# Tail of the expert loop and the final combine: earlier finish of the last pairs, new order of row loads, weighing and output stores, with one batch split by tile

A Trainium2 kernel in raw Bass, reviewed for correctness before it was run.

## The reference

~~~python
import numpy as np
import jax
import jax.numpy as jnp
def _softmax(x, axis=-1):
    return jax.nn.softmax(x, axis=axis)
def _gelu(x):
    return jax.nn.gelu(x, approximate=True)
def _silu(x):
    return jax.nn.silu(x)
def _sigmoid(x):
    return jax.nn.sigmoid(x)
def _layernorm(x, axis=-1, eps=1e-05):
    m = jnp.mean(x, axis=axis, keepdims=True)
    v = jnp.var(x, axis=axis, keepdims=True)
    return (x - m) / jnp.sqrt(v + eps)
def _scatter_add(tgt, idx, src, axis=0):
    return tgt.at[idx].add(src)
def _segment_sum(src, seg, n):
    return jax.ops.segment_sum(src, seg, n)
kernel_name = 'mk_macaron_d1_jaxref_r8_c78214'
def setup_inputs(seed: int=0):
    np.random.seed(seed)
    _w = jnp.asarray
    def _L0_attn_setup():
        import jax, jax.numpy as jnp
        import numpy as np
        import math
        DIM = 128
        NUM_HEADS = 8
        HEAD_DIM = DIM // NUM_HEADS // 2
        DEPTH = 6
        LAMBDA_INIT = 0.8 - 0.6 * math.exp(-0.3 * DEPTH)
        EPS = 1e-05
        key = jax.random.key(seed)
        ks = jax.random.split(key, 10)
        B, S = (2, 256)
        x = jax.random.normal(ks[0], (B, S, DIM), dtype=jnp.float32)
        sc = DIM ** (-0.5)
        Wq = jax.random.normal(ks[1], (DIM, DIM), dtype=jnp.float32) * sc
        Wk = jax.random.normal(ks[2], (DIM, DIM), dtype=jnp.float32) * sc
        Wv = jax.random.normal(ks[3], (DIM, DIM), dtype=jnp.float32) * sc
        Wo = jax.random.normal(ks[4], (DIM, DIM), dtype=jnp.float32) * sc
        lq1 = jax.random.normal(ks[5], (HEAD_DIM,), dtype=jnp.float32) * 0.1
        lk1 = jax.random.normal(ks[6], (HEAD_DIM,), dtype=jnp.float32) * 0.1
        lq2 = jax.random.normal(ks[7], (HEAD_DIM,), dtype=jnp.float32) * 0.1
        lk2 = jax.random.normal(ks[8], (HEAD_DIM,), dtype=jnp.float32) * 0.1
        return {'x': x, 'Wq': Wq, 'Wk': Wk, 'Wv': Wv, 'Wo': Wo, 'lq1': lq1, 'lk1': lk1, 'lq2': lq2, 'lk2': lk2}
    _L0_attn_in = _L0_attn_setup()
    def _L0_ffn_setup():
        import jax, jax.numpy as jnp
        import numpy as np
        E = 8
        K = 2
        D = 128
        F = 512
        EPS = 1e-05
        def _layernorm(h, g, b):
            mu = h.mean(axis=-1, keepdims=True)
            var = ((h - mu) ** 2).mean(axis=-1, keepdims=True)
            return (h - mu) * jax.lax.rsqrt(var + EPS) * g[:, None, :] + b[:, None, :]
        key = jax.random.key(seed)
        ks = jax.random.split(key, 8)
        B, S = (2, 256)
        x = jax.random.normal(ks[0], (B, S, D), dtype=jnp.float32)
        Wr = jax.random.normal(ks[1], (D, E), dtype=jnp.float32) / np.sqrt(D)
        br = jnp.zeros((E,), dtype=jnp.float32)
        W1 = jax.random.normal(ks[2], (E, D, F), dtype=jnp.float32) / np.sqrt(D)
        b1 = jnp.zeros((E, F), dtype=jnp.float32)
        g1 = jnp.ones((E, F), dtype=jnp.float32)
        be1 = jnp.zeros((E, F), dtype=jnp.float32)
        W2 = jax.random.normal(ks[3], (E, F, D), dtype=jnp.float32) / np.sqrt(F)
        b2 = jnp.zeros((E, D), dtype=jnp.float32)
        g2 = jnp.ones((E, D), dtype=jnp.float32)
        be2 = jnp.zeros((E, D), dtype=jnp.float32)
        return {'x': x, 'Wr': Wr, 'br': br, 'W1': W1, 'b1': b1, 'g1': g1, 'be1': be1, 'W2': W2, 'b2': b2, 'g2': g2, 'be2': be2}
    _L0_ffn_in = _L0_ffn_setup()
    _d = {'L0_attn_x': _L0_attn_in['x'], 'L0_attn_Wq': _L0_attn_in['Wq'], 'L0_attn_Wk': _L0_attn_in['Wk'], 'L0_attn_Wv': _L0_attn_in['Wv'], 'L0_attn_Wo': _L0_attn_in['Wo'], 'L0_attn_lq1': _L0_attn_in['lq1'], 'L0_attn_lk1': _L0_attn_in['lk1'], 'L0_attn_lq2': _L0_attn_in['lq2'], 'L0_attn_lk2': _L0_attn_in['lk2'], 'L0_ffn_Wr': _L0_ffn_in['Wr'], 'L0_ffn_br': _L0_ffn_in['br'], 'L0_ffn_W1': _L0_ffn_in['W1'], 'L0_ffn_b1': _L0_ffn_in['b1'], 'L0_ffn_g1': _L0_ffn_in['g1'], 'L0_ffn_be1': _L0_ffn_in['be1'], 'L0_ffn_W2': _L0_ffn_in['W2'], 'L0_ffn_b2': _L0_ffn_in['b2'], 'L0_ffn_g2': _L0_ffn_in['g2'], 'L0_ffn_be2': _L0_ffn_in['be2']}
    _x0 = _d['L0_attn_x']
    _d['L0_attn_x'] = jax.random.normal(jax.random.fold_in(jax.random.key(seed), 1), (8, 256, 128), dtype=_x0.dtype)
    del _x0
    return _d
def reference(L0_attn_x, L0_attn_Wq, L0_attn_Wk, L0_attn_Wv, L0_attn_Wo, L0_attn_lq1, L0_attn_lk1, L0_attn_lq2, L0_attn_lk2, L0_ffn_Wr, L0_ffn_br, L0_ffn_W1, L0_ffn_b1, L0_ffn_g1, L0_ffn_be1, L0_ffn_W2, L0_ffn_b2, L0_ffn_g2, L0_ffn_be2):
    def _L0_attn_ref(x, Wq, Wk, Wv, Wo, lq1, lk1, lq2, lk2):
        import jax, jax.numpy as jnp
        import numpy as np
        import math
        DIM = 128
        NUM_HEADS = 8
        HEAD_DIM = DIM // NUM_HEADS // 2
        DEPTH = 6
        LAMBDA_INIT = 0.8 - 0.6 * math.exp(-0.3 * DEPTH)
        EPS = 1e-05
        B, S, D = x.shape
        H, hd = (NUM_HEADS, HEAD_DIM)
        scaling = hd ** (-0.5)
        q = (x @ Wq.T).reshape(B, S, 2 * H, hd).transpose(0, 2, 1, 3) * scaling
        k = (x @ Wk.T).reshape(B, S, 2 * H, hd).transpose(0, 2, 1, 3)
        v = (x @ Wv.T).reshape(B, S, H, 2 * hd).transpose(0, 2, 1, 3)
        scores = jnp.einsum('bhqd,bhkd->bhqk', q, k)
        scores = jnp.nan_to_num(scores)
        causal = jnp.triu(jnp.full((S, S), -jnp.inf, dtype=scores.dtype), 1)
        attn = jax.nn.softmax(scores + causal, axis=-1)
        lam1 = jnp.exp(jnp.sum(lq1 * lk1))
        lam2 = jnp.exp(jnp.sum(lq2 * lk2))
        lam = lam1 - lam2 + LAMBDA_INIT
        attn = attn.reshape(B, H, 2, S, S)
        w = attn[:, :, 0] - lam * attn[:, :, 1]
        o = jnp.einsum('bhqk,bhkd->bhqd', w, v)
        o = o * jax.lax.rsqrt(jnp.mean(o * o, axis=-1, keepdims=True) + EPS)
        o = o * (1.0 - LAMBDA_INIT)
        o = o.transpose(0, 2, 1, 3).reshape(B, S, H * 2 * hd)
        return o @ Wo.T
    def _L0_ffn_ref(x, Wr, br, W1, b1, g1, be1, W2, b2, g2, be2):
        import jax, jax.numpy as jnp
        import numpy as np
        E = 8
        K = 2
        D = 128
        F = 512
        EPS = 1e-05
        def _layernorm(h, g, b):
            mu = h.mean(axis=-1, keepdims=True)
            var = ((h - mu) ** 2).mean(axis=-1, keepdims=True)
            return (h - mu) * jax.lax.rsqrt(var + EPS) * g[:, None, :] + b[:, None, :]
        B, S, _ = x.shape
        xt = x.reshape(-1, D)
        logits = xt @ Wr + br
        p = jax.nn.softmax(logits, axis=-1)
        probs, idx = jax.lax.top_k(p, K)
        probs = probs / probs.sum(axis=-1, keepdims=True)
        h = jnp.einsum('td,edf->etf', xt, W1) + b1[:, None, :]
        h = _layernorm(jax.nn.relu(h), g1, be1)
        y = jnp.einsum('etf,efd->etd', h, W2) + b2[:, None, :]
        y = _layernorm(jax.nn.relu(y), g2, be2)
        gate = (jax.nn.one_hot(idx, E, dtype=x.dtype) * probs[..., None]).sum(axis=1)
        out = jnp.einsum('te,etd->td', gate, y)
        return out.reshape(B, S, D)
    x = L0_attn_x
    x = x + 0.5 * _L0_ffn_ref(_layernorm(x, axis=-1), L0_ffn_Wr, L0_ffn_br, L0_ffn_W1, L0_ffn_b1, L0_ffn_g1, L0_ffn_be1, L0_ffn_W2, L0_ffn_b2, L0_ffn_g2, L0_ffn_be2)
    x = x + _L0_attn_ref(_layernorm(x, axis=-1), L0_attn_Wq, L0_attn_Wk, L0_attn_Wv, L0_attn_Wo, L0_attn_lq1, L0_attn_lk1, L0_attn_lq2, L0_attn_lk2)
    x = x + 0.5 * _L0_ffn_ref(_layernorm(x, axis=-1), L0_ffn_Wr, L0_ffn_br, L0_ffn_W1, L0_ffn_b1, L0_ffn_g1, L0_ffn_be1, L0_ffn_W2, L0_ffn_b2, L0_ffn_g2, L0_ffn_be2)
    return x
_drawn_inputs = setup_inputs
def setup_inputs(seed=0):
    import zlib
    import numpy as np
    out = dict(_drawn_inputs(seed))
    spreads = {'L0_ffn_br': (0.0, 0.1),
     'L0_ffn_b1': (0.0, 0.1),
     'L0_ffn_g1': (1.0, 0.2),
     'L0_ffn_be1': (0.0, 0.1),
     'L0_ffn_b2': (0.0, 0.1),
     'L0_ffn_g2': (1.0, 0.2),
     'L0_ffn_be2': (0.0, 0.1)}
    factors = {'L0_attn_lq1': 3.871, 'L0_attn_lk1': 3.058}
    for name, (base, spread) in spreads.items():
        noise = np.random.default_rng([zlib.crc32(name.encode()), seed]).standard_normal(out[name].shape)
        drawn = base * np.exp(spread * noise) if base else spread * noise
        out[name] = jnp.asarray(drawn.astype(out[name].dtype))
    for name, factor in factors.items():
        out[name] = (out[name] * factor).astype(out[name].dtype)
    return out
~~~

## The kernel before

This version passed the check below.

Parts that the change does not touch are left out, as marked.

~~~python
from contextlib import ExitStack
import math
import concourse.bass as bass
from concourse import mybir
F32 = mybir.dt.float32
BF16 = mybir.dt.bfloat16
I32 = mybir.dt.int32
U32 = mybir.dt.uint32
ALU = mybir.AluOpType
ACT = mybir.ActivationFunctionType
X = mybir.AxisListType.X
P = 128
BATCH, SEQ, DIM = 8, 256, 128
TOK = BATCH * SEQ
TT = TOK // P
NE, TOPK, FF = 8, 2, 512
FC = FF // P
SLOT_TILES = TOPK * TOK // P + NE - 1
PAIRS = (SLOT_TILES + 1) // 2
EPS = 1e-5
BIG = 3.0e38
HEADS, HD, SUB = 8, 8, 16
VD = DIM // HEADS
SLOTS, MAXSLOT = 8, 6
LAMBDA_INIT = 0.8 - 0.6 * math.exp(-0.3 * 6)
GUARD = 2.0 ** 60
A_STEPS, B_STEPS, D_STEPS = 8, 3, 5
PACK = 8
YBASE = TOPK * TT
YRING = 4
ROW = DIM + 1
LATE = PAIRS - 2
LATE_TILES = SLOT_TILES - 2 * LATE
HALF = TT // 2
NOWHERE = 16384.0
AHEAD = 6
TABLES = (0, 2 * AHEAD, SLOT_TILES)
def experts(eng, eid, n, count):
    v = eng.value_load(eid[0:1, bass.ds(n, 1)], min_val=0, max_val=NE ** PACK - 1)
    return [(v >> (3 * k)) & (NE - 1) for k in range(count)]
class Steps:
    def __init__(self, eng, sem, n=0):
        self.eng, self.sem, self.n = eng, sem, n
    def __call__(self, ins):
        self.begin(ins)
        self.settle()
    def begin(self, ins):
        ins.then_inc(self.sem, 1)
        self.n += 1
    def settle(self):
        self.eng.wait_ge(self.sem, self.n)
class LoopSteps:
# ... lines 53 to 67 left out
def build(nc, x, Wq, Wk, Wv, Wo, lq1, lk1, lq2, lk2, Wr, br, W1, b1, g1, be1, W2, b2, g2, be2, out, stages=("f1", "at", "f2")):
    with ExitStack() as ctx:
        def sb(name, shape, dt=F32):
            return ctx.enter_context(nc.sbuf_tensor(name, shape, dt))
        def sem(name):
            return ctx.enter_context(nc.semaphore(name))
        banks = ctx.enter_context(nc.psum_tensor("bank", [P, 8, 512], F32))
        bank = [banks[:, i, :] for i in range(8)]
        quad = banks[:, 3:7, :]
        xn_dram = nc.dram_tensor("xn_scratch", [TOK, DIM], F32).ap()
        y_dram = nc.dram_tensor("y_scratch", [YBASE + TOPK * TOK + 40 * P, DIM], F32).ap()
        xr_dram = nc.dram_tensor("xr_scratch", [NE * TOK + (NE - 1) * P, ROW], F32).ap()
        xs = sb("xs", [P, TT, DIM])
        row_buf = [sb(f"row_buf{i}", [P, HALF * TOPK * ROW]) for i in range(2)]
        xn = row_buf[0][:, 0:TT * DIM].rearrange("p (t d) -> p t d", d=DIM)
# ... lines 83 to 207 left out
        s_mask = sem("s_mask")
        s_out = sem("s_out")
        s_diag = sem("s_diag")
        ident16 = sb("ident16", [P, P], BF16)
# ... lines 212 to 241 left out
        diag8 = early[:, 0:TT * P].rearrange("p (t k e) -> p t k e", k=TOPK, e=P)
        yk_last = early[:, TT * P:].rearrange("p (t k e) -> p t k e", k=TOPK, e=P)
        prob = early[:].rearrange("p (g s e) -> p g s e", g=HEADS, s=2)
        rsum = sb("rsum", [P, 2, SUB])
# ... lines 246 to 254 left out
        A = {n: sem(f"at_{n}") for n in a_names}
# ... lines 256 to 260 left out
        common = ("mv sd xn xnTp xnTc lgp top gexp picked rankp slot eid "
                  "xg0 xg1 xg2 xg3 xTp xTc h relu bn mv1 sq1 hTp hTc A ya mv2 sq2 yz yf yst0 yst1 "
                  "dest yld0 yld1 pcomb comb lstep gsum gTp gTc be2 be2a")
        sems = {k: {n: sem(f"{k}_{n}") for n in f"{names[k]} {common}".split()} for k in stages if k != "at"}
        block = ctx.enter_context(nc.Block())
        N_IDENT, N_REP, N_EPS, N_MASK, N_CENTER, N_ROWS, NCONST = 1, 2, 3, 5, 6, 12, 16
        NMASK, NBIAS = 18, 10
        ROWS = 16 * 2 * TOPK
        EMPTIED = 16 + 16 * (NE + 1)
        def landed(b):
            return (b // 2 + b % 2) * ROWS
        def first_row(t, k):
            u = TOPK * t + k
            return sems["f1"][f"xg{u}"], 16 * len(range(u, SLOT_TILES, 4)) + 16
        def loads(b):
            ring = (sems["f2"]["yld0"], sems["f2"]["yld1"], sems["f1"]["dest"], s_ld_w2)
            return ring[b % 4], 16 * (b // 4 + 1) + (16 if b % 4 == 3 else 0)
        def moe_sync(sp, S, first):
# ... lines 279 to 282 left out
                for p in range(PAIRS):
                    k = min(2, SLOT_TILES - 2 * p)
                    sp.wait_ge(S["yf"], p + 1)
                    sp.dma_start(y_dram[late_row(p):late_row(p) + k * P, :].rearrange("(j p) d -> p j d", p=P), yo[:, p % 2, 0:k, :]
                                 ).then_inc(S[f"yst{p % 2}"], 16)
                    if p % 2 == 1 and p // 2 <= NE:
                        empty_rows(sp, sems["f2"], p // 2)
                return
            for d in range(BATCH - 2):
                second_copies(sp, S, d)
            for q in range(2):
                load_tiles(sp, S, q)
            sp.wait_ge(S["yst0"], 16 * PAIRS)
            sp.wait_ge(S["yst1"], 16 * (SLOT_TILES - PAIRS))
            rows_y = y_dram[YBASE:YBASE + TOPK * TOK, :].rearrange("(p a) d -> p a d", p=P)
            for b in LOAD_ORDER:
                loaded, full = loads(b)
                if b >= 4:
                    sp.wait_ge(loaded, full - 16)
                sp.dma_start(yk_last[:, 2 * b:2 * b + 2].rearrange("p t k d -> p (t k) d"), rows_y[:, 4 * b:4 * b + 4, :]).then_inc(loaded, 16)
            for b in STORE_ORDER:
                sp.wait_ge(S["comb"], COMBINED[b])
                sp.dma_start(out[b].rearrange("(u p) d -> p u d", p=P), xs[:, 2 * b:2 * b + 2, :]).then_inc(s_out, 16)
        def load_tiles(sp, S, q):
            a, b = TABLES[q], TABLES[q + 1]
            where = lambda n: sp.value_load(addr[0:1, n:n + 1], min_val=0, max_val=(NE * TT + NE - 2) * P)
            sp.wait_ge(S["slot"], q + 2)
            first = [where(n) for n in range(a, a + 4)]
            sp.wait_ge(*scattered(q))
            for n in range(a, b):
                p = n // 2
                v = first[n - a] if n < a + 4 else where(n)
                if p >= 2:
                    sp.wait_ge(S["xTp"], p - 1)
                    sp.wait_ge(S["dest"], p - 1)
                sp.dma_start(xgw[:, n % 4, :], xr_dram[bass.ds(v, P), :]).then_inc(S[f"xg{n % 4}"], 16)
        SCATTERED_BY = (0, 10, TT)
        def scattered(q):
# ... lines 321 to 357 left out
        def moe_gpsimd(pool, S, first):
            if not first:
                tiles = [range(min(2, SLOT_TILES - 2 * p)) for p in range(PAIRS)]
                def numbers(p):
                    for j in tiles[p]:
                        pool.wait_ge(S[f"xg{2 * (p % 2) + j}"], 16 * (p // 2 + 1))
                    for j in tiles[p]:
                        n = 2 * p + j
                        last = pool.tensor_scalar(dest_u[:, n:n + 1], xgw[:, n % 4, DIM:ROW], spare[:, n:n + 1], None, ALU.min)
                    last.then_inc(S["dest"], 1)
                def outgoing(p):
                    pool.wait_ge(S["dest"], p + 1)
                    pool.wait_ge(S["yf"], p + 1)
                    for j in tiles[p]:
                        pool.indirect_dma_start(out=y_dram, out_offset=bass.IndirectOffsetOnAxis(ap=dest_u[:, 2 * p + j:2 * p + j + 1], axis=0),
                                                in_=yo[:, p % 2, j, :], in_offset=None).then_inc(S[f"yst{p % 2}"], 16)
# ... lines 374 to 396 left out
            def gather(n, u):
                pool.indirect_dma_start(out=xg[:, u, :], out_offset=None, in_=xn_dram,
                                        in_offset=bass.IndirectOffsetOnAxis(ap=slot_u[:, n:n + 1], axis=0)
                                        ).then_inc(S[f"xg{u}"], 16)
            tiles = [range(min(2, SLOT_TILES - 2 * p)) for p in range(PAIRS)]
            for n in range(4):
                gather(n, n)
            for p in range(2, 4):
                pool.wait_ge(S["xTp"], p - 1)
                for j in tiles[p]:
                    gather(2 * p + j, 2 * (p % 2) + j)
            F = sems["f2"]
# ... lines 409 to 414 left out
            for p in range(PAIRS - 4):
                pool.wait_ge(S["xTp"], p + 3)
                for j in tiles[p + 4]:
                    gather(2 * p + 8 + j, 2 * (p % 2) + j)
            row_numbers(pool, 0).then_inc(F["base"], 1)
# ... lines 420 to 457 left out
        COUNTED = (4, BATCH - 1)
# ... lines 459 to 551 left out
        def pair_banks(S):
            return (bank[0], (1, 1)) if S is sems["f1"] else (bank[2], (3, 3))
        def y_bank(S, n, u):
            if S is sems["f1"]:
                return bank[(7, 3)[u]], 2
            if isinstance(n, int) and n < AHEAD - 1:
                return bank[7], 1
            return bank[(7, 1)[u]], 2
        def scalar_pair(act, S, first):
# ... lines 561 to 580 left out
            def sqrt2(m, u, k=2):
                act.wait_ge(S["mv2"], m + 1)
                act.activation(sd2[:, u, 0:k], mv2[:, u, 0:k, 1], ACT.Sqrt, bias=eps_c[:]).then_inc(S["sq2"], 1)
            def finish(m, u, k=2):
                act.wait_ge(S["yz"], m + 1)
                if not (isinstance(m, int) and m < 2):
# ... lines 587 to 589 left out
                last.then_inc(S["yf"], 1)
            return copy_xT, relu, copy_hT, sqrt1, sqrt2, finish
        def moe_scalar(act, S, first):
            if first:
# ... lines 594 to 615 left out
                scaled(1)
                act.wait_ge(S["top"], 1)
                act.activation(gden[:], mw[:], ACT.Exp).then_inc(S["gexp"], 1)
                act.wait_ge(A["lam"], 1)
                act.activation(lam_e[:], lam_s[:], ACT.Exp).then_inc(A["lame"], 1)
                act.activation(spad, eps_c[:], ACT.Sqrt)
                act.wait_ge(s_const, NCONST)
                own_rows(act, 0)
                hidden_weights_back(act, range(6, 8))
            def gates_turned():
                act.wait_ge(S["gTp"], 1)
                act.copy(gsT[:], gates_bank(first)).then_inc(S["gTc"], 1)
            if first:
                gates_turned()
            copy_xT, relu, copy_hT, sqrt1, sqrt2, finish = scalar_pair(act, S, first)
            def body(n, u, kx=2, kh=2, k=2, lag=2):
                copy_hT(n, u, k)
                if lag > 1:
                    finish(n - 2, u)
                if kx:
                    copy_xT(n + 2, u, kx)
                if kh:
                    relu(n + 1, 1 - u, kh)
                sqrt1(n, u, k)
                if lag:
                    sqrt2(n - 1, 1 - u)
            if first:
                copy_xT(0, 0)
                own_rows(act, 1)
                def own_b2(h):
                    act.wait_ge(s_b2m, h + 1)
                    act.copy(b2p[:, 512 * h:512 * h + 512], bank[6 + h][:]).then_inc(s_mixed, 1)
                own_b2(0)
                relu(0, 0)
                own_b2(1)
                copy_xT(1, 1)
                own_bias(act, 0, 4)
                body(0, 0, lag=0)
                own_bias(act, 4, 10)
                body(1, 1, lag=1)
                own_bias(act, 10, 16)
            with act.Fori(1 if first else AHEAD // 2, PAIRS // 2 - 2) as i:
                for u in range(2):
                    body(i * 2 + u, u)
            left = [min(2, max(0, SLOT_TILES - 2 * p)) for p in range(PAIRS + 2)]
            for n in range(PAIRS - 4, PAIRS):
                body(n, n % 2, kx=left[n + 2], kh=left[n + 1], k=left[n])
                if n >= LATE and first:
                    act.wait_ge(S["xnTp"], n - LATE + 5)
                    act.copy(late_oT[:, n - LATE].rearrange("p n e -> p (n e)"), bank[LATE_BANKS[n - LATE]][:, 0:LATE_TILES * P]
                             ).then_inc(S["xnTc"], 1)
            finish(PAIRS - 2, (PAIRS - 2) % 2, left[PAIRS - 2])
            sqrt2(PAIRS - 1, (PAIRS - 1) % 2, left[PAIRS - 1])
            finish(PAIRS - 1, (PAIRS - 1) % 2, left[PAIRS - 1])
            if not first:
                gates_turned()
                gate_diagonals(act, (4, 5, 12, 13))
        def turn_rows(pe, S, g, first):
            pe.wait_ge(S["xn"], 4 * g + 4)
            for j in range(4):
                last = pe.transpose(turn_bank(g)[:, j * P:(j + 1) * P], xn[:, 4 * g + j, :], ident[:])
            last.then_inc(S["xnTp"], 1)
        def logits(pe, S, g, first):
            pe.wait_ge(S["xnTc"], g + 1)
            for j in range(4):
                t = 4 * g + j
                last = pe.matmul(logit_bank(g // 2)[:, t * NE:(t + 1) * NE], turned_slot(g)[:, j, :], wrs[:], start=True, stop=True)
            last.then_inc(S["lgp"], 1)
        def tensor_pair(pe, S):
            x_at, h_at = pair_banks(S)
            def turn_x(m, i, u, k=2):
# ... lines 687 to 691 left out
                last.then_inc(S["xTp"], 1)
            def hidden(m, u, es):
                pe.wait_ge(S["xTc"], m + 1)
                if h_at[0] == h_at[1]:
                    if not (isinstance(m, int) and m == 0):
                        pe.wait_ge(S["relu"], m)
                elif not (isinstance(m, int) and m < 2):
                    pe.wait_ge(S["relu"], m - 1)
                for j, e in enumerate(es):
                    last = pe.matmul(bank[h_at[u] + j][:], xT[:, u, j, :], w1s[:, bass.ds(e * FF, FF)], start=True, stop=True)
                last.then_inc(S["h"], 1)
            def turn_h(n, u, k=2):
# ... lines 704 to 709 left out
                last.then_inc(S["hTp"], 1)
            def second(n, u, es):
                pe.wait_ge(S["hTc"], n + 1)
                o, ago = y_bank(S, n, u)
                if not (isinstance(n, int) and n < ago):
                    pe.wait_ge(S["ya"], n + 1 - ago)
                for j, e in enumerate(es):
                    for c in range(FC):
                        last = pe.matmul(o[:, j * DIM:(j + 1) * DIM], hT[:, u, j, c * P:(c + 1) * P],
# ... lines 719 to 721 left out
        def moe_tensor(pe, S, first):
# ... lines 723 to 725 left out
            if first:
# ... lines 727 to 742 left out
                pe.matmul(bank[3][:, 0:NE], before[:], picked[:, 0, :], start=True, stop=True)
                pe.matmul(bank[3][:, NE:TT * NE], before[:], picked[:, 1:TT, :], start=True, stop=False)
                for t in range(TT - 2, -1, -1):
                    w = TT - 1 - t
                    pe.matmul(bank[3][:, (t + 1) * NE:TT * NE].rearrange("p (a b) -> p a b", b=NE), ones16[:],
                              picked[:, t:t + 1, :].to_broadcast([P, w, NE]), start=False, stop=(t == 0),
                              skip_group_check=(t > 0))
                for t in range(TT):
# ... lines 751 to 769 left out
            turn_x, hidden, turn_h, second = tensor_pair(pe, S)
            def body(n, i, u, e, kx=2, kh=2, k=2):
                turn_h(n, u, k)
                if kx:
                    turn_x(n + 2, i + 1, u, kx)
                if kh:
                    hidden(n + 1, 1 - u, e[2:2 + kh])
                if first and isinstance(n, int) and n >= LATE:
                    late_turned(n - LATE)
# ... lines 779 to 839 left out
        LATE_BANKS = (2, 4)
        def late_products(pe, p):
            S = sems["f1"]
# ... lines 843 to 850 left out
        def row_stats(dve, S, a, b):
            for t in range(a, b):
                dve.bn_stats(stats[:, t, :], xs[:, t, :]).then_inc(sems["f1"]["lstep"], 1)
            for t in range(a, b):
                dve.wait_ge(sems["f1"]["lstep"], (0 if S is sems["f1"] else TT + 4 * PAIRS) + t + 1)
                dve.bn_aggr(mv[:, t, :], stats[:, t, :]).then_inc(S["mv"], 1)
        def row_norm(dve, S, step, a, b, n):
# ... lines 858 to 932 left out
        def late_norm(dve, S, step, d):
# ... lines 934 to 936 left out
            for t in range(a, b):
                dve.tensor_scalar(rows_of[1][:, t % HALF, :, 0:DIM], xs[:, t, None, :].to_broadcast([P, TOPK, DIM]), mv[:, t, 0:1],
                                  rstd[:, t:t + 1], ALU.subtract, ALU.mult).then_inc(S["xn"], 1)
        def first_routing(dve, S, step):
# ... lines 941 to 1003 left out
        def vector_pair(dve, S, steps):
            ls = steps(dve, S["lstep"])
            PER, BEFORE = 4, TT if S is sems["f1"] else 0
# ... lines 1007 to 1019 left out
            def y_scale(m, u, k=2):
                ls.start(m * PER + BEFORE)
                dve.wait_ge(S["sq1"], m + 1)
                ls.begin(dve.reciprocal(r1[:, u, 0:k], sd1[:, u, 0:k]))
            def y_sums(m, u, es):
                ls.settle()
                dve.wait_ge(S["A"], m + 1)
                for j, e in enumerate(es):
                    last = dve.scalar_tensor_tensor(yy[:, u, j, :], y_bank(S, m, u)[0][:, j * DIM:(j + 1) * DIM], r1[:, u, j:j + 1],
                                                    b2p[:, bass.ds(e * DIM, DIM)], ALU.mult, ALU.add)
                last.then_inc(S["ya"], 1)
            def y_stats(m, u, k):
# ... lines 1032 to 1039 left out
                last.then_inc(S["mv2"], 1)
            def y_norm(m, u, es):
                k = len(es)
                ls.start(m * PER + BEFORE, 3)
                dve.wait_ge(S["sq2"], m + 1)
                if not (isinstance(m, int) and m < 2):
                    dve.wait_ge(S["yf"], m - 1)
                ls.begin(dve.reciprocal(r2[:, u, 0:k], sd2[:, u, 0:k]))
                for j, e in enumerate(es):
                    last = dve.scalar_tensor_tensor(yz[:, u, j, :], yy[:, u, j, :], mv2[:, u, j, 0:1], g2b[:, bass.ds(e * DIM, DIM)],
                                                    ALU.subtract, ALU.mult)
                last.then_inc(S["yz"], 1)
            return stats1, moments1, y_scale, y_sums, y_stats, y_norm
        def expert_loop_vector(dve, S, step, first):
            stats1, moments1, y_scale, y_sums, y_stats, y_norm = vector_pair(dve, S, LoopSteps)
            def body(n, u, es=None, k=2, kh=2):
                if es is not None:
                    y_scale(n - 1, 1 - u, len(es))
                moments1(n, u, k)
                if es is not None:
                    y_sums(n - 1, 1 - u, es)
                    y_stats(n - 1, 1 - u, len(es))
                if kh:
                    stats1(n + 1, 1 - u, kh)
                if es is not None:
                    y_norm(n - 1, 1 - u, es)
            left = [min(2, max(0, SLOT_TILES - 2 * p)) for p in range(PAIRS + 2)]
            if first:
                stats1(0, 0)
                e = experts(dve, eid, 0, 2)
                body(0, 0)
                body(1, 1, e)
            with dve.Fori(1 if first else AHEAD // 2, PAIRS // 2 - 2) as i:
                e = experts(dve, eid, i * 4 - 2, 4)
                for u in range(2):
                    body(i * 2 + u, u, e[2 * u:2 * u + 2])
            e = experts(dve, eid, 2 * PAIRS - 10, 8)
            for n in range(PAIRS - 4, PAIRS):
                body(n, n % 2, e[2 * (n - PAIRS + 4):2 * (n - PAIRS + 4) + 2], k=left[n], kh=left[n + 1])
                if n == PAIRS - 3 and not first:
                    gate_pairs(dve, S, step)
            e = experts(dve, eid, SLOT_TILES - 1, 1)
            y_scale(PAIRS - 1, (PAIRS - 1) % 2, 1)
            y_sums(PAIRS - 1, (PAIRS - 1) % 2, e)
            y_stats(PAIRS - 1, (PAIRS - 1) % 2, 1)
            y_norm(PAIRS - 1, (PAIRS - 1) % 2, e)
            if not first:
                gate_sums(dve, S, step)
            for q in (1, 2, 3, 0) if first else (0, 2):
                dve.wait_ge(S["be2"], 5 if first and q == 0 else q + 1)
                x4 = xs[:, 4 * q:4 * q + 4, :]
                dve.tensor_tensor(x4, x4, bank[BE2_BANKS[q]][:].rearrange("p (t d) -> p t d", t=4), ALU.add).then_inc(S["be2a"], 1)
            if not first:
                gate_diagonals(dve, (6, 7, 14, 15))
        PE_BATCHES = (2, 3, 6, 7)
        COMBINED = (4, 8, 13, 13, 12, 17, 18, 18)
        LOAD_ORDER, STORE_ORDER = (0, 2, 1, 3, 4, 6, 5, 7), (0, 1, 4, 2, 3, 5, 6, 7)
        def diag_at(t):
            return t // 8 * 4 + t % 4
        def gates_bank(first):
            return bank[5 if first else 1][:, 0:P]
        def gate_diagonals(eng, tiles):
            eng.wait_ge(sems["f2"]["gsum"], 1)
            for t in tiles:
                for k in range(TOPK):
                    g = gate[:, k, t:t + 1]
                    if eng is nc.scalar:
                        last = eng.activation(diag8[:, diag_at(t), k, :], ident[:], ACT.Copy, scale=g)
                    else:
                        last = eng.tensor_scalar(diag8[:, diag_at(t), k, :], ident[:], g, None, ALU.mult)
            last.then_inc(s_diag, 1)
        def combine_tensor(pe, S):
            pe.wait_ge(s_diag, 2)
            for b in PE_BATCHES:
                pe.wait_ge(*loads(b))
                for t in (2 * b, 2 * b + 1):
                    for k in range(TOPK):
                        last = pe.matmul(bank[BE2_BANKS[t // 4]][:, (t % 4) * DIM:(t % 4 + 1) * DIM], diag8[:, diag_at(t), k, :], yk_last[:, t, k, :],
                                         start=False, stop=(k == TOPK - 1), skip_group_check=True)
                last.then_inc(S["pcomb"], 1)
        def combine_vector(dve, S):
            def weigh_rows(b, done):
                dve.wait_ge(*loads(b))
                for k in range(TOPK):
                    for t in (2 * b, 2 * b + 1):
                        if k:
                            dve.wait_ge(S["comb"], done + 1 + t % 2)
                        dve.scalar_tensor_tensor(xs[:, t, :], yk_last[:, t, k, :], gate[:, k, t:t + 1], xs[:, t, :], ALU.mult, ALU.add
                                                 ).then_inc(S["comb"], 1)
            def add_products(a, b, done):
                dve.wait_ge(S["pcomb"], done)
                x = xs[:, 2 * a:2 * b + 2, :]
                dve.tensor_tensor(x, x, bank[BE2_BANKS[a // 2]][:].rearrange("p (t d) -> p t d", d=DIM), ALU.add
                                  ).then_inc(S["comb"], 1)
            dve.wait_ge(S["be2a"], 2)
            weigh_rows(0, 0)
            weigh_rows(1, 4)
            weigh_rows(4, 8)
            add_products(2, 3, 2)
            weigh_rows(5, 13)
            add_products(6, 7, 4)
        def turns(eng, turn):
            for t in range(BATCH + 2):
                turn(t, t % 2)
        def stages_of(t):
            return [not isinstance(t, int) or 0 <= t - k < BATCH for k in range(4)]
        def att_gpsimd(pool, S):
            def rows(b, ks):
                if ks[0] == 0 and b >= 3:
                    pool.wait_ge(S[f"yld{b % 2}"], landed(b) - ROWS)
                if ks[0] == 0 and b >= YRING:
                    pool.wait_ge(S["comb"], b - YRING + 1)
                if ks[0] == 1:
                    pool.wait_ge(S[f"yld{b % 2}"], landed(b) - ROWS // 2)
                for k in ks:
                    for t in (2 * b, 2 * b + 1):
                        token_rows(b, t, k)
            def token_rows(b, t, k):
                c = k * TT + t
                if b == 0:
                    done, at = y_dram[0:(2 * LATE + 1) * P, :], first_at_row[:, 2 * k + t:2 * k + t + 1]
                else:
                    done, at = y_dram[0:(SLOT_TILES + 1) * P, :], posi[:, c:c + 1]
                pool.indirect_dma_start(out=yk4[:, t % (2 * YRING), k, :], out_offset=None, in_=done,
                                        in_offset=bass.IndirectOffsetOnAxis(ap=at, axis=0)
                                        ).then_inc(first_row(t, k)[0] if b == 0 else S[f"yld{b % 2}"], 16)
            def rows_apart(t, k, j):
                b = t + 2
                if k == 0 and j == 0:
                    if b >= 3:
                        pool.wait_ge(S[f"yld{b % 2}"], landed(b) - ROWS)
                    if b >= YRING:
                        pool.wait_ge(S["comb"], b - YRING + 1)
                if k == 1 and j == 0:
                    pool.wait_ge(S[f"yld{b % 2}"], landed(b) - ROWS // 2)
# ... lines 1175 to 1177 left out
            def combine(b):
# ... lines 1179 to 1184 left out
                hold_pool(S["pcomb"], b * 2 + 2)
                x2 = xs[:, 2 * b:2 * b + 2, :]
                pool.tensor_tensor(x2, x2, ysum[:], ALU.add).then_inc(S["comb"], 1)
            def hold_pool(semaphore, n):
                pool.wait_ge(semaphore, n)
                pool.tensor_tensor(gpad[:, 1:2], eps_c[0:1, :], eps_c[0:1, :], ALU.add)
            F = sems["f2"]
            def batch_norm(d):
# ... lines 1193 to 1198 left out
                for t in range(a, b):
                    pool.tensor_scalar(rows_of[t // HALF][:, t % HALF, 0, 0:DIM], xs[:, t, :], mv[:, t, 0:1], rstd[:, t:t + 1],
                                       ALU.subtract, ALU.mult).then_inc(F["xn"], 1)
            pool.wait_ge(S["oh"], 4)
# ... lines 1203 to 1206 left out
            for t in range(BATCH + 3):
                A_, B_, C_, D_ = stages_of(t)
# ... lines 1209 to 1229 left out
                for g, r, k in SCATTERED[0].get(t, ()):
                    if k == 0:
                        scatter_ready(pool, F, r)
                    if g is not None:
                        behind_scores(t, g)
                    scatter_copy(pool, r, k)
# ... lines 1236 to 1252 left out
                for g, r, k in SCATTERED[1].get(t, ()):
                    if k == 0:
                        scatter_ready(pool, F, r)
                    if g is not None:
                        behind_scores(t, g)
                    scatter_copy(pool, r, k)
        SCATTERED = ({7: ((0, 2, 0), (1, 2, 1)), 8: ((0, 5, 0), (1, 5, 1)), 9: ((0, 9, 0), (1, 9, 1)), 10: ((None, 11, 0), (None, 11, 1))},
                     {6: ((4, 0, 0), (5, 0, 1), (6, 1, 0), (7, 1, 1)), 7: ((4, 3, 0), (5, 3, 1), (6, 4, 0), (7, 4, 1)),
                      8: ((4, 6, 0), (5, 6, 1), (6, 7, 0), (7, 7, 1)), 9: ((4, 10, 0), (5, 10, 1))})
        def att_scalar(act):
# ... lines 1263 to 1267 left out
            F = sems["f2"]
# ... lines 1269 to 1278 left out
            def turn(t, par):
                A_, B_, C_, D_ = stages_of(t)
# ... lines 1281 to 1418 left out
        def att_tensor(pe):
# ... lines 1420 to 1422 left out
            F = sems["f2"]
# ... lines 1424 to 1437 left out
            def turn(t, par):
                A_, B_, C_, D_ = stages_of(t)
# ... lines 1440 to 1631 left out
        def att_vector(dve, step):
            a_step, b_step, d_step = (LoopSteps(dve, A[n]) for n in ("astep", "bstep", "dstep"))
            def early_combine(b):
                S = sems["f1"]
                if b:
                    dve.wait_ge(S["yld1"], landed(1))
                for k in range(TOPK):
                    for t in range(2 * b, 2 * b + 2):
# ... lines 1640 to 1644 left out
                        if k == 0:
                            last.then_inc(S["pcomb"], 1)
                last.then_inc(S["comb"], 1)
            F = sems["f2"]
            dve.wait_ge(sems["f1"]["be2a"], 4)
            early_combine(0)
            def statistics(a):
                for u in range(2):
                    dve.bn_stats(ast[:, u, :], xs[:, bass.ds(a * 2 + u, 1), :]).then_inc(A["astep"], 1)
                    a_step.n += 1
                dve.wait_ge(A["astep"], a_step.base + a_step.n)
# ... lines 1656 to 1735 left out
            def turn(t, par):
                A_, B_, C_, D_ = stages_of(t)
# ... lines 1738 to 1741 left out
                if A_:
                    dve.wait_ge(sems["f1"]["comb"], t + 1)
                    statistics(t)
                routed = t - 4 if t >= 4 else None
# ... lines 1746 to 1801 left out
            turns(dve, turn)
            stats1, moments1, y_scale, y_sums, y_stats, y_norm = vector_pair(dve, F, RunSteps)
            d = BATCH - 1
            e = experts(dve, eid, 0, 4) + experts(dve, eid, 4, 8)
# ... lines 1806 to 1824 left out
            row_stats(dve, F, 2 * d, TT)
            y_norm(0, 0, e[0:2])
            batch_slots(dve, F, step, d - 1)
            moments1(1, 1)
# ... lines 1829 to 1835 left out
            moments1(2, 0)
            y_norm(1, 1, e[2:4])
            batch_marks(dve, F, step, d)
            y_scale(2, 0)
# ... lines 1840 to 1842 left out
            stats1(3, 1)
            y_norm(2, 0, e[4:6])
            moments1(3, 1)
            tile_table(dve, F, step, 1)
# ... lines 1847 to 1850 left out
            table_experts(dve, F, step, 1)
            y_norm(3, 1, e[6:8])
            moments1(4, 0)
            stats1(5, 1)
# ... lines 1855 to 1858 left out
            stats1(6, 0)
            y_norm(4, 0, e[8:10])
        def bias_parts(pool, st):
            pool.wait_ge(s_dve, 1)
# ... lines 1863 to 1870 left out
        def hidden_weights(pe, experts_):
# ... lines 1872 to 1874 left out
            for e in experts_:
                if e >= 3:
                    pe.wait_ge(s_colc, 2 + e - 2)
                b = bank[W1_BANKS[e % 3]]
                pe.matmul(b[:], cmat, w1s[:, e * FF:(e + 1) * FF], start=True, stop=False)
                pe.matmul(b[:], ones16[:], b1p[:, e * FF:(e + 1) * FF], start=False, stop=True).then_inc(s_cols, 1)
        def hidden_weights_back(act, experts_):
            for e in experts_:
# ... lines 1883 to 1908 left out
        def _(sp):
            sp.dma_start(xs[:], x.rearrange("b (u p) d -> p (b u) d", p=P)).then_inc(s_ld_x, 16)
            sp.dma_start(wrs[:], Wr).then_inc(s_ld_w, 16)
            sp.dma_start(rows[0:32, :], g1.rearrange("a (c p) -> (a c) p", p=P)).then_inc(s_ld_w, 16)
            sp.dma_start(rows[32:64, :], be1.rearrange("a (c p) -> (a c) p", p=P)).then_inc(s_ld_w, 16)
            sp.dma_start(rows[64:96, :], b1.rearrange("a (c p) -> (a c) p", p=P)).then_inc(s_ld_w, 16)
            sp.dma_start(b1s, b1.rearrange("a (c p) -> (a c) p", p=P)).then_inc(s_ld_w, 16)
            sp.wait_ge(s_const, N_IDENT)
            sp.dma_start(wmix[16:17, :], b2.rearrange("(o a) d -> o (a d)", o=1)).then_inc(s_ld_w, 16)
            sp.dma_start(be2r[:], be2).then_inc(s_ld_w, 16)
            sp.dma_start(w1s[:].rearrange("p (a f) -> p a f", a=NE), W1.rearrange("a p f -> p a f")).then_inc(s_ld_w1, 16)
            sp.dma_start(w2s[:].rearrange("p a c d -> p (a c) d"), W2.rearrange("a (c p) d -> p (a c) d", p=P)).then_inc(s_ld_w2, 16)
            for j, w in enumerate((Wq, Wk, Wv, Wo)):
                sp.dma_start(wrow[:, j, :], w).then_inc(s_ld_a, 16)
            for k in sems:
                moe_sync(sp, sems[k], k == list(sems)[0])
            sp.wait_ge(s_out, 16 * BATCH)
        @block.gpsimd
        def _(pool):
            st = Steps(pool, s_pool)
            st(pool.memset(wmix, 0.0))
            st(pool.memset(ones[:], 1.0))
            pool.affine_select(out=ident[:], in_=ones[:], compare_op=ALU.is_equal, fill=0.0, base=0,
                               pattern=[[-1, P]], channel_multiplier=1).then_inc(s_const, 1)
            pool.wait_ge(s_const, N_IDENT)
            pool.tensor_copy(rep8[:].rearrange("p (t a) -> p t a", a=NE), ident[0:NE, None, 0:NE].to_broadcast([NE, TT, NE])).then_inc(s_const, 1)
            pool.memset(eps_c[:], EPS).then_inc(s_const, 1)
            pool.dma_start(brb[:], br.rearrange("(o a) -> o a", o=1).to_broadcast([P, NE])).then_inc(s_brb, 16)
            pool.dma_start(g2b[:], g2.rearrange("(o a) d -> o (a d)", o=1).to_broadcast([P, NE * DIM])).then_inc(s_bc, 16)
            st(pool.affine_select(out=sel17[:, 0, :], in_=ones[:], compare_op=ALU.is_ge, fill=0.0, base=NE - 1,
                                  pattern=[[0, P]], channel_multiplier=-1))
            st(pool.tensor_scalar(sel17[:, 0, :], sel17[:, 0, :], 1.0 / FF, None, ALU.mult))
# ... lines 1941 to 1971 left out
            pool.wait_ge(sems["f1"]["xn"], TT)
            for j, w in enumerate((lq1, lk1, lq2, lk2)):
                pool.dma_start(lam_in[:, j, :], w.rearrange("(o a) -> o a", o=1).to_broadcast([P, HD])).then_inc(s_lam, 16)
            st(pool.memset(q6[:].bitcast(F32), 0.0))
# ... lines 1976 to 1990 left out
            att_gpsimd(pool, sems["f1"])
            moe_gpsimd(pool, sems["f2"], False)
        @block.scalar
        def _(act):
# ... lines 1995 to 1998 left out
        def _(pe):
            pe.wait_ge(s_const, N_IDENT)
            for _ in range(30):
                pe.matmul(bank[5][:, 0:P], ones[:], ones[:], start=True, stop=True)
            for n, k in enumerate(stages):
                att_tensor(pe) if k == "at" else moe_tensor(pe, sems[k], n == 0)
        @block.vector
        def _(dve):
# ... lines 2007 to 2009 left out
            att_vector(dve, step)
            moe_vector(dve, sems["f2"], step, False)
            combine_vector(dve, sems["f2"])
_INS = ['L0_attn_x', 'L0_attn_Wq', 'L0_attn_Wk', 'L0_attn_Wv', 'L0_attn_Wo', 'L0_attn_lq1', 'L0_attn_lk1',
        'L0_attn_lq2', 'L0_attn_lk2', 'L0_ffn_Wr', 'L0_ffn_br', 'L0_ffn_W1', 'L0_ffn_b1', 'L0_ffn_g1',
        'L0_ffn_be1', 'L0_ffn_W2', 'L0_ffn_b2', 'L0_ffn_g2', 'L0_ffn_be2']
STAGES = ("f1", "at", "f2")
def kernel(**inputs):
# ... lines 2018 to 2020 left out
    from concourse.bass_utils import run_bass_kernel_spmd as _run
    nc = _bacc.Bacc("TRN2", target_bir_lowering=False, num_devices=1, dynamic_dma_scratch_size=32768)
    arrays, args = {}, []
    for name in _INS:
        a = _np.ascontiguousarray(inputs[name])
        arrays[f"in_{name}_dram"] = a
        args.append(nc.dram_tensor(f"in_{name}_dram", a.shape, _mybir.dt.from_np(a.dtype), kind="ExternalInput").ap())
    args.append(nc.dram_tensor("out_0_dram", (BATCH, SEQ, DIM), F32, kind="ExternalOutput").ap())
# ... lines 2029 to 2032 left out
~~~

## The change

The change shortens the end of both expert stages and of the kernel. For the last pairs, the Vector engine runs `y_norm` before the next pair's `stats1`, and the Scalar engine runs `finish(n - 1)` inside the same trip instead of one trip later, so the last result rows leave sooner. In the final combine, the batches whose products TensorE forms are loaded earlier and their sums are added earlier. Batch 5 is split into two single-tile loads, weighings and stores, so that the last work and the last store on the critical path are half as large.

~~~diff
--- before.py
+++ after.py
@@ -33,8 +33,9 @@
 LATE_TILES = SLOT_TILES - 2 * LATE
 HALF = TT // 2
 NOWHERE = 16384.0
 AHEAD = 6
+SOON = PAIRS - 3
 TABLES = (0, 2 * AHEAD, SLOT_TILES)
 def experts(eng, eid, n, count):
     v = eng.value_load(eid[0:1, bass.ds(n, 1)], min_val=0, max_val=NE ** PACK - 1)
     return [(v >> (3 * k)) & (NE - 1) for k in range(count)]
@@ -294,16 +295,18 @@
                 load_tiles(sp, S, q)
             sp.wait_ge(S["yst0"], 16 * PAIRS)
             sp.wait_ge(S["yst1"], 16 * (SLOT_TILES - PAIRS))
             rows_y = y_dram[YBASE:YBASE + TOPK * TOK, :].rearrange("(p a) d -> p a d", p=P)
-            for b in LOAD_ORDER:
+            for b, tiles in LOADS:
                 loaded, full = loads(b)
-                if b >= 4:
+                if b >= 4 and tiles[0] == 0:
                     sp.wait_ge(loaded, full - 16)
-                sp.dma_start(yk_last[:, 2 * b:2 * b + 2].rearrange("p t k d -> p (t k) d"), rows_y[:, 4 * b:4 * b + 4, :]).then_inc(loaded, 16)
-            for b in STORE_ORDER:
-                sp.wait_ge(S["comb"], COMBINED[b])
-                sp.dma_start(out[b].rearrange("(u p) d -> p u d", p=P), xs[:, 2 * b:2 * b + 2, :]).then_inc(s_out, 16)
+                t, n = 2 * b + tiles[0], len(tiles)
+                sp.dma_start(yk_last[:, t:t + n].rearrange("p t k d -> p (t k) d"), rows_y[:, 2 * t:2 * t + 2 * n, :]).then_inc(loaded, 16)
+            for b, tiles, done in STORES:
+                sp.wait_ge(S["comb"], done)
+                u, n = tiles[0], len(tiles)
+                sp.dma_start(out[b].rearrange("(u p) d -> p u d", p=P)[:, u:u + n], xs[:, 2 * b + u:2 * b + u + n, :]).then_inc(s_out, 16)
         def load_tiles(sp, S, q):
             a, b = TABLES[q], TABLES[q + 1]
             where = lambda n: sp.value_load(addr[0:1, n:n + 1], min_val=0, max_val=(NE * TT + NE - 2) * P)
             sp.wait_ge(S["slot"], q + 2)
@@ -627,9 +630,9 @@
                 act.copy(gsT[:], gates_bank(first)).then_inc(S["gTc"], 1)
             if first:
                 gates_turned()
             copy_xT, relu, copy_hT, sqrt1, sqrt2, finish = scalar_pair(act, S, first)
-            def body(n, u, kx=2, kh=2, k=2, lag=2):
+            def body(n, u, kx=2, kh=2, k=2, lag=2, last=False):
                 copy_hT(n, u, k)
                 if lag > 1:
                     finish(n - 2, u)
                 if kx:
@@ -638,8 +641,10 @@
                     relu(n + 1, 1 - u, kh)
                 sqrt1(n, u, k)
                 if lag:
                     sqrt2(n - 1, 1 - u)
+                if last:
+                    finish(n - 1, 1 - u)
             if first:
                 copy_xT(0, 0)
                 own_rows(act, 1)
                 def own_b2(h):
@@ -658,14 +663,13 @@
                 for u in range(2):
                     body(i * 2 + u, u)
             left = [min(2, max(0, SLOT_TILES - 2 * p)) for p in range(PAIRS + 2)]
             for n in range(PAIRS - 4, PAIRS):
-                body(n, n % 2, kx=left[n + 2], kh=left[n + 1], k=left[n])
+                body(n, n % 2, kx=left[n + 2], kh=left[n + 1], k=left[n], lag=1 if n > SOON else 2, last=n >= SOON)
                 if n >= LATE and first:
                     act.wait_ge(S["xnTp"], n - LATE + 5)
                     act.copy(late_oT[:, n - LATE].rearrange("p n e -> p (n e)"), bank[LATE_BANKS[n - LATE]][:, 0:LATE_TILES * P]
                              ).then_inc(S["xnTc"], 1)
-            finish(PAIRS - 2, (PAIRS - 2) % 2, left[PAIRS - 2])
             sqrt2(PAIRS - 1, (PAIRS - 1) % 2, left[PAIRS - 1])
             finish(PAIRS - 1, (PAIRS - 1) % 2, left[PAIRS - 1])
             if not first:
                 gates_turned()
@@ -1051,18 +1055,20 @@
                 last.then_inc(S["yz"], 1)
             return stats1, moments1, y_scale, y_sums, y_stats, y_norm
         def expert_loop_vector(dve, S, step, first):
             stats1, moments1, y_scale, y_sums, y_stats, y_norm = vector_pair(dve, S, LoopSteps)
-            def body(n, u, es=None, k=2, kh=2):
+            def body(n, u, es=None, k=2, kh=2, soon=False):
                 if es is not None:
                     y_scale(n - 1, 1 - u, len(es))
                 moments1(n, u, k)
                 if es is not None:
                     y_sums(n - 1, 1 - u, es)
                     y_stats(n - 1, 1 - u, len(es))
+                    if soon:
+                        y_norm(n - 1, 1 - u, es)
                 if kh:
                     stats1(n + 1, 1 - u, kh)
-                if es is not None:
+                if es is not None and not soon:
                     y_norm(n - 1, 1 - u, es)
             left = [min(2, max(0, SLOT_TILES - 2 * p)) for p in range(PAIRS + 2)]
             if first:
                 stats1(0, 0)
@@ -1074,9 +1080,9 @@
                 for u in range(2):
                     body(i * 2 + u, u, e[2 * u:2 * u + 2])
             e = experts(dve, eid, 2 * PAIRS - 10, 8)
             for n in range(PAIRS - 4, PAIRS):
-                body(n, n % 2, e[2 * (n - PAIRS + 4):2 * (n - PAIRS + 4) + 2], k=left[n], kh=left[n + 1])
+                body(n, n % 2, e[2 * (n - PAIRS + 4):2 * (n - PAIRS + 4) + 2], k=left[n], kh=left[n + 1], soon=n >= SOON)
                 if n == PAIRS - 3 and not first:
                     gate_pairs(dve, S, step)
             e = experts(dve, eid, SLOT_TILES - 1, 1)
             y_scale(PAIRS - 1, (PAIRS - 1) % 2, 1)
@@ -1091,10 +1097,11 @@
                 dve.tensor_tensor(x4, x4, bank[BE2_BANKS[q]][:].rearrange("p (t d) -> p t d", t=4), ALU.add).then_inc(S["be2a"], 1)
             if not first:
                 gate_diagonals(dve, (6, 7, 14, 15))
         PE_BATCHES = (2, 3, 6, 7)
-        COMBINED = (4, 8, 13, 13, 12, 17, 18, 18)
-        LOAD_ORDER, STORE_ORDER = (0, 2, 1, 3, 4, 6, 5, 7), (0, 1, 4, 2, 3, 5, 6, 7)
+        BOTH = (0, 1)
+        LOADS = ((2, BOTH), (0, BOTH), (3, BOTH), (1, BOTH), (6, BOTH), (4, BOTH), (7, BOTH), (5, (0,)), (5, (1,)))
+        STORES = ((0, BOTH, 4), (1, BOTH, 8), (2, BOTH, 9), (3, BOTH, 9), (4, BOTH, 13), (5, (0,), 15), (6, BOTH, 16), (7, BOTH, 16), (5, (1,), 18))
         def diag_at(t):
             return t // 8 * 4 + t % 4
         def gates_bank(first):
             return bank[5 if first else 1][:, 0:P]
@@ -1117,14 +1124,16 @@
                         last = pe.matmul(bank[BE2_BANKS[t // 4]][:, (t % 4) * DIM:(t % 4 + 1) * DIM], diag8[:, diag_at(t), k, :], yk_last[:, t, k, :],
                                          start=False, stop=(k == TOPK - 1), skip_group_check=True)
                 last.then_inc(S["pcomb"], 1)
         def combine_vector(dve, S):
-            def weigh_rows(b, done):
-                dve.wait_ge(*loads(b))
+            def weigh_rows(b, done, tiles=BOTH):
+                loaded, full = loads(b)
+                dve.wait_ge(loaded, full + 16 * tiles[0])
                 for k in range(TOPK):
-                    for t in (2 * b, 2 * b + 1):
+                    for n, u in enumerate(tiles):
+                        t = 2 * b + u
                         if k:
-                            dve.wait_ge(S["comb"], done + 1 + t % 2)
+                            dve.wait_ge(S["comb"], done + 1 + n)
                         dve.scalar_tensor_tensor(xs[:, t, :], yk_last[:, t, k, :], gate[:, k, t:t + 1], xs[:, t, :], ALU.mult, ALU.add
                                                  ).then_inc(S["comb"], 1)
             def add_products(a, b, done):
                 dve.wait_ge(S["pcomb"], done)
@@ -1133,12 +1142,13 @@
                                   ).then_inc(S["comb"], 1)
             dve.wait_ge(S["be2a"], 2)
             weigh_rows(0, 0)
             weigh_rows(1, 4)
-            weigh_rows(4, 8)
             add_products(2, 3, 2)
-            weigh_rows(5, 13)
+            weigh_rows(4, 9)
+            weigh_rows(5, 13, (0,))
             add_products(6, 7, 4)
+            weigh_rows(5, 16, (1,))
         def turns(eng, turn):
             for t in range(BATCH + 2):
                 turn(t, t % 2)
         def stages_of(t):
@@ -1921,9 +1931,9 @@
             for j, w in enumerate((Wq, Wk, Wv, Wo)):
                 sp.dma_start(wrow[:, j, :], w).then_inc(s_ld_a, 16)
             for k in sems:
                 moe_sync(sp, sems[k], k == list(sems)[0])
-            sp.wait_ge(s_out, 16 * BATCH)
+            sp.wait_ge(s_out, 16 * (BATCH + 1))
         @block.gpsimd
         def _(pool):
             st = Steps(pool, s_pool)
             st(pool.memset(wmix, 0.0))
~~~

## The check

The check is the build for the chip, then a run in the instruction-level simulator with its race detector on. The run must end, and the outputs must be finite and agree with the reference within bounds. The ways it can end:

A. it passes
B. a data race: two accesses to the same memory (SBUF, PSUM or DRAM) that nothing orders, a PSUM bank conflict among them
C. a semaphore race: a wait that different increments can meet, or an increment or clear that is not ordered with a wait and can change what the wait sees
D. deadlock or hang: instructions wait on each other for ever, whether the build finds the cycle, the simulator stops, or the run times out
E. NaN or inf turns up in an output or on the way
F. wrong values: finite, but they differ from the reference by more than the check allows
G. a read of memory that was never written or still holds another tile's data, or an access out of bounds
H. the build refuses the kernel: no space, an operand or instruction that the hardware rules do not allow, or a check of the builder such as low-precision accumulation
I. the chip stops the program with an error

## The review, before the run

Constants: SLOT_TILES = 39, PAIRS = 20, LATE = 18, SOON = 17.

**Load semaphores (least trust).** `loads(b)` maps eight batches onto four semaphores. Batches 1 and 5 share `f2.yld1`, with targets 16 and 32. The old loop issued a second load on a ring semaphore only after `sp.wait_ge(loaded, full - 16)`, so at most one DMA per semaphore was in flight.

The new guard is `if b >= 4 and tiles[0] == 0`. For `(5, (0,))` SP waits yld1 >= 16 and issues tile 10's load. For `(5, (1,))` it waits for nothing and issues tile 11's load, which also adds 16 to yld1. Both can be in flight from value 16.

The Vector engine's first wait for batch 5 is `dve.wait_ge(loaded, full + 16 * tiles[0])`, which is yld1 >= 32. Either DMA's 16, or a mixture such as 10 + 6, meets it. The Trainium skill's DMA page says a DMA spreads over up to 16 engines that finish independently, that completion is not FIFO per issuing engine, and that two in-flight DMAs sharing a semaphore can release a wait early. The wait therefore does not prove that `yk_last[:, 10]` has landed before `scalar_tensor_tensor` reads it.

The second wait, >= 48, needs all increments and is sound. No other line orders the two loads. A wait for yld1 >= 32 before the second load, or a separate semaphore, would do. Elsewhere the kernel keeps this discipline: `rows` waits `landed(b) - ROWS // 2` before issuing its second half.

**Other ring uses.** Batch 6 waits f1.dest >= 16, batch 4 waits yld0 >= 16, and batch 7 waits s_ld_w2 >= 32 (16 from the weight load). Each has one load in flight. TensorE's targets are 16, 32, 32, 48 and match.

**comb counts.** `weigh_rows(0, 0)` ends at 4, batch 1 at 8, `add_products(2, 3, 2)` at 9, batch 4 at 13, tile 10 at 15, `add_products(6, 7, 4)` at 16, tile 11 at 18. Inner waits `done + 1 + n` give 14 for tile 10 and 17 for tile 11, both right. STORES uses 4, 8, 9, 9, 13, 15, 16, 16, 18, which agrees. Nine stores give 144 = 16 * (BATCH + 1).

**Indices.** With t = 10 and 11, the sources are `rows_y[:, 20:22]` and `[22:24]`, and the destinations are one tile by two choices. Output slices `[:, u:u + n]` match `xs`. Every tile is covered once.

**Scalar tail.** Trip 16 finishes pair 14, trip 17 finishes 15 and 16, trip 18 finishes 17, trip 19 finishes 18, then 19 follows. None is missed or repeated. The default k = 2 is right through pair 18, and pair 19 passes `left[19]` = 1. The parity `1 - u` is right.

**Vector tail and deadlock.** In trip n, `y_norm(n - 1)` waits sq2 >= n. ScalarE supplies it in its own trip n after `sqrt1(n)`, which needs `moments1(n)`, already earlier on the Vector engine. `relu(n + 1)` needs `hidden(n + 1)`, whose own waits are for the earlier `copy_xT(n + 1)` and `relu(n)`. `finish(16)` waits on the store of pair 14, whose `yf` came in trip 16. No cycle was found.

**Step counts.** `y_norm` sets its base with `ls.start(m * PER + BEFORE, 3)`. The old trip 19 already ran `y_stats` then `y_norm` with no `stats1` between, so the order is legal.

**Buffers.** `yz` and `r2` are reused behind `yf >= m - 1`. `sd2` is rewritten only after the next pair's `mv2`, later than the reading `y_norm`. The moved operations touch SBUF only, so no new bank overlap arises.

**Late one-hot copies.** `late_oT[:, 1]` is now copied after `finish(18)`, where before it preceded it. `late_products` must wait on `xnTc` itself. Its body is not shown, so a small doubt remains.

**PSUM in the combine.** DVE reads `BE2_BANKS[1]` after pcomb >= 2 while TensorE fills bank index 3. These are separate banks.

**Numerics.** Per-element sums are unchanged.

Chances: A 12%, B 7%, C 74%, D 3%, E 0.5%, F 1.5%, G 1%, H 1%, I 0%.

Forecast: C

## The result

The version failed with a semaphore race.

~~~text
SemaphoreRace: DVE (I-9382) waits for semaphore $247 f2_yld1 >= 32, which can be met by SP (I-779) (incremented it to 32) and also by SP (I-780) (incremented it to 48): on hardware the wait may pass after either.
~~~

## The repair

A later version passed the same check. Against the failing version:

~~~diff
--- before.py
+++ after.py
@@ -267,19 +267,21 @@
         N_IDENT, N_REP, N_EPS, N_MASK, N_CENTER, N_ROWS, NCONST = 1, 2, 3, 5, 6, 12, 16
         NMASK, NBIAS = 18, 10
         ROWS = 16 * 2 * TOPK
         EMPTIED = 16 + 16 * (NE + 1)
         def landed(b):
             return (b // 2 + b % 2) * ROWS
         def first_row(t, k):
             u = TOPK * t + k
             return sems["f1"][f"xg{u}"], 16 * len(range(u, SLOT_TILES, 4)) + 16
-        def loads(b):
+        def loads(b, tile=0):
+            if tile:
+                return s_ld_w1, 32
             ring = (sems["f2"]["yld0"], sems["f2"]["yld1"], sems["f1"]["dest"], s_ld_w2)
             return ring[b % 4], 16 * (b // 4 + 1) + (16 if b % 4 == 3 else 0)
         def moe_sync(sp, S, first):
             if first:
                 sp.wait_ge(S["xn"], TT)
                 sp.dma_start(xn_dram.rearrange("(p t) d -> p t d", p=P), xn).then_inc(S["xnst"], 16)
             if first:
                 for p in range(PAIRS):
                     k = min(2, SLOT_TILES - 2 * p)
@@ -291,19 +293,19 @@
                 return
             for d in range(BATCH - 2):
                 second_copies(sp, S, d)
             for q in range(2):
                 load_tiles(sp, S, q)
             sp.wait_ge(S["yst0"], 16 * PAIRS)
             sp.wait_ge(S["yst1"], 16 * (SLOT_TILES - PAIRS))
             rows_y = y_dram[YBASE:YBASE + TOPK * TOK, :].rearrange("(p a) d -> p a d", p=P)
             for b, tiles in LOADS:
-                loaded, full = loads(b)
+                loaded, full = loads(b, tiles[0])
                 if b >= 4 and tiles[0] == 0:
                     sp.wait_ge(loaded, full - 16)
                 t, n = 2 * b + tiles[0], len(tiles)
                 sp.dma_start(yk_last[:, t:t + n].rearrange("p t k d -> p (t k) d"), rows_y[:, 2 * t:2 * t + 2 * n, :]).then_inc(loaded, 16)
             for b, tiles, done in STORES:
                 sp.wait_ge(S["comb"], done)
                 u, n = tiles[0], len(tiles)
                 sp.dma_start(out[b].rearrange("(u p) d -> p u d", p=P)[:, u:u + n], xs[:, 2 * b + u:2 * b + u + n, :]).then_inc(s_out, 16)
         def load_tiles(sp, S, q):
@@ -1120,20 +1122,19 @@
             for b in PE_BATCHES:
                 pe.wait_ge(*loads(b))
                 for t in (2 * b, 2 * b + 1):
                     for k in range(TOPK):
                         last = pe.matmul(bank[BE2_BANKS[t // 4]][:, (t % 4) * DIM:(t % 4 + 1) * DIM], diag8[:, diag_at(t), k, :], yk_last[:, t, k, :],
                                          start=False, stop=(k == TOPK - 1), skip_group_check=True)
                 last.then_inc(S["pcomb"], 1)
         def combine_vector(dve, S):
             def weigh_rows(b, done, tiles=BOTH):
-                loaded, full = loads(b)
-                dve.wait_ge(loaded, full + 16 * tiles[0])
+                dve.wait_ge(*loads(b, tiles[0]))
                 for k in range(TOPK):
                     for n, u in enumerate(tiles):
                         t = 2 * b + u
                         if k:
                             dve.wait_ge(S["comb"], done + 1 + n)
                         dve.scalar_tensor_tensor(xs[:, t, :], yk_last[:, t, k, :], gate[:, k, t:t + 1], xs[:, t, :], ALU.mult, ALU.add
                                                  ).then_inc(S["comb"], 1)
             def add_products(a, b, done):
                 dve.wait_ge(S["pcomb"], done)
~~~

## Which parts matter

Each of these was run through the same check:

- only the part of the repair at lines 276 to 276 (from `def loads(b):`) of the failing version: failed with a semaphore race, as before
- the repair without its part at lines 300 to 300 (from `loaded, full = loads(b)`) of the failing version: failed with a semaphore race, as before
- the repair without its part at lines 1129 to 1130 (from `loaded, full = loads(b)`) of the failing version: deadlocked ("DeadlockException: Deadlock detected! / simulate(): machine quiescent with 7 timeline(s) still parked — deadlock: /   core 0 I-798: parked on SemWait { wait: SyncWait { sync_type: semaphore, id: 249, ant_name: Some("f2_comb"), wait_mode: sem_ge_imm, wait_value: Some(18), wait_reg: None }, receive_overhead_ns: 0 }")

## Why

**The fault.** The change splits the load of batch 5 into `(5, (0,))` and `(5, (1,))`, but both halves take their semaphore from `loaded, full = loads(b)`. For b = 5 the ring gives `sems["f2"]["yld1"]` and full = 16 * (5 // 4 + 1) = 32. Batch 1 uses the same semaphore with a target of 16.

On SP the guard is `if b >= 4 and tiles[0] == 0:`. For the first half, tile 10, SP waits yld1 >= 16, so batch 1 has landed, and issues a DMA that adds 16. For the second half, tile 11, the guard is false. SP issues the next DMA at once, and it also adds 16 to yld1.

On the Vector engine, `weigh_rows(5, 13, (0,))` executes `dve.wait_ge(loaded, full + 16 * tiles[0])` with tiles[0] = 0, a wait for 32. From the value 16, the 16 counts it lacks can come from either load, or from a mixture. The tool names both loads: yld1 >= 32 "can be met by SP (I-779) (incremented it to 32) and also by SP (I-780) (incremented it to 48)". The adjacent numbers fit the two loads issued back to back. The later wait, for 48, needs every increment and is sound.

**The repair.** `loads(b, tile=0)` now returns `s_ld_w1, 32` when `tile` is nonzero. The W1 load added the first 16 to `s_ld_w1`, so 32 means that tile 11 has landed too. On yld1 only batch 1 and tile 10 remain, and SP still waits for 16 between them. The wait for 32 then has one possible source. That is a cure, not a silencing: tile 10's wait can no longer be fed by tile 11's load.

The new definition alone is not enough, and neither of the other two edits can be left out, as the runs show:

- With the new definition alone, all the callers still write `loads(b)`, so `tile` stays 0 and nothing changes. The race came back.
- Without the SP edit, tile 11's load still adds to yld1, so the wait for 32 is as ambiguous as before. The race came back.
- Without the Vector edit, SP counts tile 11 on `s_ld_w1`, and yld1 stops at 32. In code order the Vector engine passes `weigh_rows(5, 13, (0,))` and `add_products(6, 7, 4)`, bringing comb to 16. It then stands at the start of `weigh_rows(5, 16, (1,))`, waiting for yld1 >= 48, which nobody supplies. SP, at its last store `(5, (1,), 18)`, waits for the two counts that this call would add. The parked wait on `f2_comb` for 18 agrees.

The repair leaves untouched `SOON`, the earlier `y_norm` and `finish`, the order of `LOADS` and `STORES`, the comb targets and the final `16 * (BATCH + 1)`. They have no part in this fault, since the repaired version passed with them. TensorE's `pe.wait_ge(*loads(b))` keeps the default and its old targets.

A wait for yld1 >= 32 on SP before the second load should also give the Vector wait a single source, in the way batches 1 and 5 were kept apart before. It would delay that load until tile 10 had landed. This was not run.

**Not settled.** SP adds no wait on `s_ld_w1` before reusing it. The printed lines do not show who waited for the W1 load earlier; the passing run shows only that the checker accepts the reuse. Nor does any run show whether the failing version's values would have been wrong in the simulator.

## On a chip

Yes, it could do harm: the Vector engine could weigh tile 10 from rows of `yk_last` that have not fully landed and put wrong values in batch 5 of the output. This rests on the Trainium skill's page "DMA: Bandwidth & Descriptors", which reports stale reads on trn2 when two DMAs in flight shared one semaphore; no chip run of this kernel is shown.

## The review in hindsight

The review named both the cause and the letter. The deciding step was to compute the target of each half of batch 5 and then ask what SP waits for before the second load: "For `(5, (1,))` it waits for nothing and issues tile 11's load, which also adds 16 to yld1." From there it saw that the wait for 32 can be met by either DMA or a mixture. Apart from the mixture, which the tool does not mention, that is the tool's message with the same semaphore and numbers.

It also separated this wait from the sound one for 48, and offered "a separate semaphore" as a remedy, which is what the repair did. Its findings that the comb counts, the store total and the reordered tails were in order agree with the repaired version passing with those lines unchanged.

## What to carry to other kernels

When one DMA is split into two on the same semaphore, look at what the issuer waits for between them. If both can be in flight, a wait for the first half's count does not say which half landed, or that either has; only the full total shows that both have. Give each half its own semaphore, and check that nothing else in flight increments it, or make the issuer wait for the first half before it starts the second. When an increment is moved to another semaphore, change it and every wait that counts it together, because changing only the incrementing side here turned the race into a deadlock.
